# A change to a kernel

A Trainium2 kernel in raw Bass. Each change is traced through the code before it is run; then its result is given, and at the end why.

## The inputs

From the reference program:

~~~python
kernel_name = 'mk_adj_resnorm_d1_adj_r2_7b90ea'
_drawn_inputs = setup_inputs
def setup_inputs(seed: int=0):
    np.random.seed(seed)
    _w = jnp.asarray
    def _rec_inputs():
        import jax
        import jax.numpy as jnp
        _gk = jax.random.key(seed)
        x = -0.000929 + 1 * jax.random.normal(jax.random.fold_in(_gk, 1), (1354, 256), jnp.float32)
        _w = (1.0 + jnp.arange(1354, dtype=jnp.float32)) ** (-0.5)
        _w = _w / _w.mean()
        _pij = jnp.clip(0.0118168 * _w[:, None] * _w[None, :], 0.0, 1.0)
        _a = jax.random.uniform(jax.random.fold_in(_gk, 2), (1354, 1354)) < _pij
        _af = _a.astype(jnp.float32)
        _af = _af * jax.random.uniform(jax.random.fold_in(_gk, 3), (1354, 1354), jnp.float32, 0.05, 5.22011)
        adj = _af
        return (x, adj)
    x, adj = _rec_inputs()
    def _L0_gnn_setup():
        import jax, jax.numpy as jnp
        import numpy as np
        N = 1024
        HID = 256
        H = 8
        key = jax.random.key(seed)
        ks = jax.random.split(key, 8)
        x = jax.random.normal(ks[0], (N, HID), dtype=jnp.float32)
        sp = jax.random.normal(ks[1], (N, N), dtype=jnp.float32)
        zero_mask = jax.random.uniform(ks[2], (N, N)) < 0.2
        spatial_encoding = jnp.where(zero_mask, 0.0, sp)
        edge_encoding = jax.random.normal(ks[3], (N, N), dtype=jnp.float32)
        s = 1.0 / np.sqrt(HID)
        Wq = jax.random.normal(ks[4], (HID, HID * H), dtype=jnp.float32) * s
        Wk = jax.random.normal(ks[5], (HID, HID * H), dtype=jnp.float32) * s
        Wv = jax.random.normal(ks[6], (HID, HID * H), dtype=jnp.float32) * s
        Wout = jax.random.normal(ks[7], (HID * H, HID), dtype=jnp.float32) * (1.0 / np.sqrt(HID * H))
        return {'x': x, 'spatial_encoding': spatial_encoding, 'edge_encoding': edge_encoding, 'Wq': Wq, 'Wk': Wk, 'Wv': Wv, 'Wout': Wout}
    _L0_gnn_all = _L0_gnn_setup()
    _L0_gnn_in = {k: v for k, v in _L0_gnn_all.items() if k in ('Wq', 'Wk', 'Wv', 'Wout')}
    del _L0_gnn_all
    return {'x': x, 'adj': adj, 'L0_gnn_Wq': _L0_gnn_in['Wq'], 'L0_gnn_Wk': _L0_gnn_in['Wk'], 'L0_gnn_Wv': _L0_gnn_in['Wv'], 'L0_gnn_Wout': _L0_gnn_in['Wout']}
def setup_inputs(seed=0):
    import zlib
    import numpy as np
    out = dict(_drawn_inputs(seed))
    spreads = {}
    factors = {}
    for name, (base, spread) in spreads.items():
        noise = np.random.default_rng([zlib.crc32(name.encode()), seed]).standard_normal(out[name].shape)
        drawn = base * np.exp(spread * noise) if base else spread * noise
        out[name] = jnp.asarray(drawn.astype(out[name].dtype))
    for name, factor in factors.items():
        out[name] = (out[name] * factor).astype(out[name].dtype)
    return out
~~~

## The kernel

This version passes the check below. Parts that the changes do not touch are left out, as marked.

~~~python
import concourse.bass as bass
from concourse import mybir
from contextlib import ExitStack
FP32 = mybir.dt.float32
F32R = mybir.dt.float32r
BF16 = mybir.dt.bfloat16
ACT = mybir.ActivationFunctionType
ALU = mybir.AluOpType
N = 1354
D = 256
H = 8
P = 128
C = H
DC = D // P
TILES = -(-N // P)
NP = TILES * P
LAST = N - (TILES - 1) * P
PARTS = 3
STEP = (N - 1) // PARTS
WIN = STEP + 1
FLAT = N * C
BANK = 512
CG = 4
SQ = 32
BLOCKS = -(-N // SQ)
NB = BLOCKS * SQ
QK_SETS = 2 * DC * C // CG
USES = QK_SETS // 2
EARLY_X = -(-WIN // P)
LANDS = 4
BUFS = 3
EDGES = 3
TERMS = ((0, 0), (0, 1), (1, 0))
SPANS = ((0, 512), (512, 1024), (1024, N))
HALVES = ((0, 5), (5, TILES))
MASKED = 1e30
FLOOR = 1e6
NOFLOOR = 3e38
EPS = 1e-5
GROUPS = 5
FIRST = tuple(2 * P * j for j in range(GROUPS))
TOGETHER = (2, 2, 2, 2, 3)
WIDE = tuple(SQ * t for t in TOGETHER)
COLS = tuple(min(4 * w, N - f) for w, f in zip(WIDE, FIRST))
MOST = max(COLS)
SHUFFLE = 8 * 16
SHUFFLE_LAST = 8 * 16
def place(t):
    j = min(t // 2, GROUPS - 1)
    return j, t - 2 * j
def attended(i):
    h, t = i // TILES, i % TILES
    if t < 3:
        return GROUPS * h - 2, (0, 4, 8)[t], (4, 8, TILES)[t]
    return GROUPS * h + (t - 1) // 2 - 2, (HALVES[1][0], 0)[t % 2], (TILES, HALVES[0][1])[t % 2]
def begun(i):
    return attended(i)[0]
def program(nc, x, adj, wq, wk, wv, wout, y):
    kscr, qscr = (nc.dram_tensor(f"{n}_spill", (P, DC, FLAT), FP32, kind="Internal").ap() for n in "kq")
    vscr = nc.dram_tensor("v_spill", (FLAT, D), FP32, kind="Internal").ap()
    escr = nc.dram_tensor("e_spill", (TILES, P, N), FP32, kind="Internal").ap()
    base = -(-nc.sbuf_base // 32) * 32
    class Region:
        at = base
# ... lines 65 to 69 left out
        def put(self, name, shape, dt):
            size = 2 if dt == BF16 else 4
            for s in shape[1:]:
                size *= s
            size = -(-size // 32) * 32
            assert self.next + size <= self.end, name
            t = nc.alloc_sbuf_tensor_at(name, shape, dt, offset=self.next)
            self.next += size
            return t
        def again(self, skip=0):
            self.next = self.start + skip
            return self
    keep = Region(13312)
# ... lines 83 to 96 left out
    mv = keep.put("mv", [P, TILES, 2], FP32)
    std = keep.put("std", [P, TILES], FP32)
    rstd = keep.put("rstd", [P, TILES], FP32)
    r = Region(LANDS * C * D * 4)
    land = [r.put(f"land{b}", [P, C * D], FP32) for b in range(LANDS)]
    r.again()
    edge = [r.put(f"edge{b}", [P, N], FP32) for b in range(EDGES)]
    kraw = r.put("kraw", [P, DC, N], FP32)
    mark = r.next - r.start
# ... lines 106 to 116 left out
    xt2 = [r.put(f"xt_{s}", [P, DC, N], F32R) for s in ("hi", "lo")]
    wv2 = [r.put(f"wv_{s}", [P, DC, C * D], F32R) for s in ("hi", "lo")]
# ... lines 119 to 127 left out
    r.again()
    qraw = r.put("qraw", [P, DC, NP], FP32)
    vraw = r.put("vraw", [P, TILES, D], FP32)
    mark = r.next - r.start
    pt_lo_0 = r.put("pt_lo0", [P, TILES, MOST], F32R)
    wo2 = [r.put(f"wo_{s}", [P, DC, D], F32R) for s in ("hi", "lo")]
    wo_raw = r.put("wo_raw", [P, DC, D], FP32)
    r.again(mark)
    v_out = [r.put(f"v_out{b}", [P, C * D], FP32) for b in range(2)]
    r.again()
    z = r.put("z", [P, TILES, D], FP32)
    xrow = r.put("xrow", [P, TILES, D], FP32)
    pt_lo_t = [pt_lo_0, pt_lo_1]
    w2 = (wk2, wq2, wv2)
    with ExitStack() as ctx:
        ps = ctx.enter_context(nc.psum_tensor("ps", [P, 8 * BANK], FP32))
        sets = [ps[:, 4 * s * BANK:4 * (s + 1) * BANK].rearrange("p (c n) -> p c n", c=4) for s in range(2)]
# ... lines 145 to 150 left out
        PAIRS = ((0, 1), (2, 3), (4, 5), (6, 7), (8, 9), (10,))
        PAIR_BANK = (3, 0, 1, 2, 3, 0)
        PAIR_GROUP = (0, 1, 2, 3, 4, 4)
        def sem(name):
            return ctx.enter_context(nc.semaphore(name))
# ... lines 156 to 159 left out
        set_full = [sem(f"set_full{s}") for s in range(2)]
        set_free = [sem(f"set_free{s}") for s in range(2)]
        spilled = [sem(f"spilled{i}") for i in range(BUFS)]
        v_spilled = [sem(f"v_spilled{i}") for i in range(2)]
        e_loaded = [sem(f"e_loaded{b}") for b in range(EDGES)]
        e_stored = [sem(f"e_stored{b}") for b in range(EDGES)]
        edge_clear, absent_known, edge_ready = sem("edge_clear"), sem("absent_known"), sem("edge_ready")
        no_absent, floor_ready = sem("no_absent"), sem("floor_ready")
        consts, zeros_made, pads_done = sem("consts"), sem("zeros_made"), sem("pads_done")
        prob_clear, pt_clear = sem("prob_clear"), sem("pt_clear")
        k_loaded, q_loaded, v_loaded, wo_loaded = sem("k_loaded"), sem("q_loaded"), sem("v_loaded"), sem("wo_loaded")
        k_hi, k_lo, q_hi, q_ready = sem("k_hi"), sem("k_lo"), sem("q_hi"), sem("q_ready")
        v_hi, v_lo, wo_hi, wo_ready = sem("v_hi"), sem("v_lo"), sem("wo_hi"), sem("wo_ready")
# ... lines 173 to 182 left out
        def groups():
            for g in range(QK_SETS):
                m, dc, cg = g // 4, g // 2 % 2, g % 2
                yield m, dc, cg, g % 2, g // 2
        def buffer_of(part, m, dc):
            n = part * 2 * DC + m * DC + dc
            return n % BUFS, n // BUFS
        def pieces():
            half = C * D // 2
            cut = [(0, k, g * half, (g + 1) * half) for g in range(2) for k in range(DC)]
# ... lines 193 to 195 left out
        K_PIECES = 2 * DC
        PIECES = K_PIECES + 2 * DC
        SPILLS = PARTS * 2 * DC
        V_USE = [PARTS * USES + t // 2 for t in range(TILES)]
        SET_ENDS = [PARTS * USES + (TILES + 1) // 2, PARTS * USES + TILES // 2]
        EDGE_ORDER = [(n + EDGES) % TILES for n in range(TILES)]
        def edge_rows(t):
            j, s = place(t)
            for a in range(4):
                n0 = FIRST[j] + WIDE[j] * a + SQ * s
                if n0 < N:
                    yield a, n0, min(SQ, N - n0)
        E_IN = [0] * EDGES
# ... lines 209 to 212 left out
        def edge_buf(i):
            b = (i + EDGES - 1) % EDGES
            return b, E_IN[b] + 16 * (i // EDGES)
        def spilled_all(engine):
            for b in range(BUFS):
                engine.wait_ge(spilled[b], 16 * len(range(b, SPILLS, BUFS)))
        block = ctx.enter_context(nc.Block())
        @block.sync
        def _(sp):
# ... lines 222 to 230 left out
            def load_edges(n):
                t, b = EDGE_ORDER[n], n % EDGES
                sp.wait_ge(w_ready, PIECES)
                if n >= EDGES:
                    sp.wait_ge(e_stored[b], 16 * (n // EDGES))
                if t >= TILES - 2:
                    sp.wait_ge(edge_clear, t - TILES + 3)
                for a, n0, rows in edge_rows(t):
                    sp.dma_start(edge[b][SQ * a:SQ * a + rows, :], adj[n0:n0 + rows, :]).then_inc(e_loaded[b], 16)
            def store_edges(n):
                t, b = EDGE_ORDER[n], n % EDGES
                sp.wait_ge(edge_ready, n + 1)
                sp.dma_start(escr[t, :, :], edge[b][:, :]).then_inc(e_stored[b], 16)
            for part in range(PARTS):
                for m, dc, cg, s, u in groups():
                    if cg == 0:
                        continue
                    buf, use = buffer_of(part, m, dc)
                    step = STEP if part < PARTS - 1 else WIN
                    for s in range(2):
                        sp.wait_ge(set_free[s], part * USES + u + 1)
                    sp.dma_start((kscr, qscr)[m][:, dc, part * STEP * C:(part * STEP + step) * C],
                                 out_buf[buf][:, 0:step * C]).then_inc(spilled[buf], 16)
                    n = part * 2 * DC + m * DC + dc - 4
                    if n > 0:
                        store_edges(n - 1)
                    if n >= 0:
                        load_edges(n)
            n = SPILLS - 4
            for t in range(TILES):
                s = t % 2
                rows = min(P, N - t * P)
                sp.wait_ge(set_free[s], V_USE[t] + 1)
                sp.dma_start(vscr[t * P * C:(t * P + rows) * C, :].rearrange("(p c) d -> p (c d)", c=C),
                             v_out[s][0:rows, :]).then_inc(v_spilled[s], 16)
                if t < TILES - n:
                    store_edges(n + t - 1)
                    load_edges(n + t)
                if t == TILES - n:
                    store_edges(TILES - 1)
                if t == 2:
                    spilled_all(sp)
                    sp.dma_start(kraw[:, :, :], kscr[:, :, 0:N]).then_inc(k_loaded, 16)
                    sp.wait_ge(pads_done, 2)
                    sp.dma_start(qraw[:, :, 0:N], qscr[:, :, 0:N]).then_inc(q_loaded, 16)
            def load_values(h):
                sp.dma_start(vraw[:, 0:TILES - 1, :],
                             vscr[h * N:h * N + (TILES - 1) * P, :].rearrange("(k p) d -> p k d", p=P)
                             ).then_inc(v_loaded, 16)
                sp.dma_start(vraw[0:LAST, TILES - 1, :], vscr[h * N + (TILES - 1) * P:(h + 1) * N, :]
                             ).then_inc(v_loaded, 16)
            def load_wout(h):
                sp.dma_start(wo_raw[:, :, :], wout[h * D:(h + 1) * D, :].rearrange("(c p) n -> p c n", p=P)
                             ).then_inc(wo_loaded, 16)
            for s in range(2):
                sp.wait_ge(v_spilled[s], 16 * (V_USE[TILES - 2 + (TILES + s) % 2] - PARTS * USES + 1))
            load_values(0)
            load_wout(0)
            def shuffle(g):
                j = g % GROUPS
                src = turned[g % 2][:, 0:BLOCKS * WIDE[j]].rearrange("p (b w) -> p b w", w=WIDE[j])
                dst = pt_lo_t[g % 2][:, :, :].bitcast(FP32)
                sp.wait_ge(pt_clear, 2)
                if g >= 2:
                    sp.wait_ge(av_done, 2 * (g - 2) + 2)
                for a in range(2):
                    w = min(WIDE[j], COLS[j] - a * WIDE[j])
                    for q in range(4):
                        nb = len(range(q, BLOCKS, 4))
                        sp.dma_start(dst[SQ * q:SQ * q + SQ, 0:nb, a * WIDE[j]:a * WIDE[j] + w],
                                     src[SQ * a:SQ * a + SQ, q:BLOCKS:4, 0:w]).then_inc(moved[g % 2], 16)
            for b in range(EDGES):
                sp.wait_ge(e_stored[b], 16 * len(range(b, TILES, EDGES)))
            for i in range(H * TILES):
                h, t = i // TILES, i % TILES
                j, s = place(t)
                if i + EDGES < H * TILES:
                    b, _ = edge_buf(i + EDGES)
                    sp.wait_ge(biased, i + 1)
                    sp.dma_start(edge[b][:, :], escr[(i + EDGES) % TILES, :, :]).then_inc(e_loaded[b], 16)
                if t == 7 and h < H - 1:
                    sp.wait_ge(q_ready, TILES * (h + 1))
                    sp.dma_start(qraw[:, :, 0:N], qscr[:, :, (h + 1) * N:(h + 2) * N]).then_inc(q_loaded, 16)
                if s == TOGETHER[j] - 1:
                    sp.wait_ge(blocked, i + 1)
                    shuffle(GROUPS * h + j)
                if h < H - 1:
                    if t == 1:
                        sp.wait_ge(k_lo, 3 * (h + 1))
                        sp.dma_start(kraw[:, :, :], kscr[:, :, (h + 1) * N:(h + 2) * N]).then_inc(k_loaded, 16)
                    if t == 6:
                        sp.wait_ge(v_lo, 2 * (h + 1))
                        load_values(h + 1)
                    if t == 7:
                        sp.wait_ge(wo_ready, h + 1)
                        load_wout(h + 1)
# ... lines 327 to 331 left out
            for t in range(TILES):
                rows = min(P, N - t * P)
                sp.wait_ge(z_normed, t + 1)
                sp.dma_start(y[t * P:t * P + rows, :], z[0:rows, t, :]).then_inc(stored, 16)
            sp.wait_ge(stored, 16 * TILES)
        @block.gpsimd
        def _(pool):
# ... lines 339 to 363 left out
            def split_q(i):
                h, t = i // TILES, i % TILES
                j, s = place(t)
                b = i % 2
                src = qraw[:, :, FIRST[j]:FIRST[j] + 4 * WIDE[j]].rearrange("p c (a w) -> p c a w", a=4)[
                    :, :, :, SQ * s:SQ * s + SQ]
                hi, lo = (q[:, :, :].rearrange("p c (a w) -> p c a w", a=4) for q in q2[b])
                if t == 0:
                    pool.wait_ge(q_loaded, 16 * (h + 1))
                if i == 0:
                    pool.wait_ge(edge_ready, TILES)
                if i >= 2:
                    pool.wait_ge(scored, i - 1)
                nc.gpsimd.tensor_tensor(hi, src, zeros[:, :, :].rearrange("p c (a w) -> p c a w", a=4), ALU.add
                                        ).then_inc(q_hi, 1)
                pool.wait_ge(q_hi, i + 1)
                nc.gpsimd.tensor_tensor(lo, src, hi.bitcast(FP32), ALU.subtract).then_inc(q_ready, 1)
            def split_v(h, half):
                k0, k1 = HALVES[half]
                pool.wait_ge(v_hi, 2 * h + half + 1)
                nc.gpsimd.tensor_tensor(v2[1][:, k0:k1, :], vraw[:, k0:k1, :], v2[0][:, k0:k1, :].bitcast(FP32),
                                        ALU.subtract).then_inc(v_lo, 1)
            def split_wo(h):
                pool.wait_ge(wo_loaded, 16 * (h + 1))
                if h > 0:
                    pool.wait_ge(y_done, GROUPS * h)
                for c in range(DC):
                    nc.gpsimd.tensor_tensor(wo2[0][:, c, :], wo_raw[:, c, :],
                                            zeros[:, :, :].rearrange("p c n -> p (c n)"), ALU.add).then_inc(wo_hi, 1)
                pool.wait_ge(wo_hi, DC * (h + 1))
                nc.gpsimd.tensor_tensor(wo2[1][:, :, :], wo_raw[:, :, :], wo2[0][:, :, :].bitcast(FP32),
                                        ALU.subtract).then_inc(wo_ready, 1)
            split_q(0)
            split_q(1)
            for s in range(2):
                pool.wait_ge(v_spilled[s], 16 * (SET_ENDS[s] - PARTS * USES))
                pool.wait_ge(set_full[s], SET_ENDS[s])
            pool.wait_ge(q_ready, 2)
            for b in range(2):
                nc.gpsimd.memset(pt_lo_t[b][3 * SQ:P, TILES - 1, :].bitcast(FP32), 0.0).then_inc(pt_clear, 1)
            pool.wait_ge(pt_clear, 2)
            def shuffle_last(g):
                h, j = g // GROUPS, g % GROUPS
                src = turned[g % 2][:, 0:BLOCKS * WIDE[j]].rearrange("p (b w) -> p b w", w=WIDE[j])
                dst = pt_lo_t[g % 2][:, :, :].bitcast(FP32)
                pool.wait_ge(blocked, h * TILES + 2 * j + TOGETHER[j])
                pool.wait_ge(pt_clear, 2)
                if g >= 2:
                    pool.wait_ge(av_done, 2 * (g - 2) + 2)
                for a in (2, 3):
                    w = min(WIDE[j], COLS[j] - a * WIDE[j])
                    for q in range(4):
                        nb = len(range(q, BLOCKS, 4))
                        pool.dma_start(dst[SQ * q:SQ * q + SQ, 0:nb, a * WIDE[j]:a * WIDE[j] + w],
                                       src[SQ * a:SQ * a + SQ, q:BLOCKS:4, 0:w]).then_inc(moved_last[g % 2], 16)
            for i in range(H * TILES):
                h, t = i // TILES, i % TILES
                if i + 2 < H * TILES:
                    split_q(i + 2)
                if t % 2 == 0 and t < TILES - 1 and GROUPS * h + t // 2 > 0:
                    shuffle_last(GROUPS * h + t // 2 - 1)
                if t in (2, 3):
                    split_v(h, t - 2)
                if t == 4:
                    split_wo(h)
            shuffle_last(GROUPS * H - 1)
        @block.scalar
        def _(act):
            def split_x(i):
                n0, n1 = xt_nodes[i]
                act.wait_ge(x_turned, i + 1)
                nc.scalar.activation(xt2[0][:, :, n0:n1], xtp[i], ACT.Copy).then_inc(xt_hi, 1)
            split_x(0)
            for n, (m, k, c0, c1, b, use) in enumerate(pieces()):
# ... lines 438 to 443 left out
            for part in range(PARTS):
                for m, dc, cg, s, u in groups():
                    buf, use = buffer_of(part, m, dc)
                    act.wait_ge(set_full[s], part * USES + u + 1)
                    if use > 0:
                        act.wait_ge(spilled[buf], 16 * use)
                    nc.scalar.activation(
                        out_buf[buf][:, :].rearrange("p (i c) -> p i c", c=C)[:, :, CG * cg:CG * cg + CG],
                        sets[s][:, :, 0:WIN].rearrange("p c i -> p i c"), ACT.Copy,
                        scale=-0.5 * D ** -0.5 if m == 1 else 1.0).then_inc(set_free[s], 1)
            def split_k(h, c):
                n0, n1 = SPANS[c]
                act.wait_ge(k_loaded, 16 * (h + 1))
                if h > 0:
                    act.wait_ge(scored, TILES * h)
                nc.scalar.activation(k2[0][:, :, n0:n1], kraw[:, :, n0:n1], ACT.Copy).then_inc(k_hi, 1)
            spilled_all(act)
            for t in range(TILES):
                s, rows = t % 2, min(P, N - t * P)
                act.wait_ge(set_full[s], V_USE[t] + 1)
                if t >= 2:
                    act.wait_ge(v_spilled[s], 16 * (t // 2))
                nc.scalar.activation(v_out[s][0:rows, :].rearrange("p (c n) -> p c n", c=4), sets[s][0:rows, :, :],
                                     ACT.Copy).then_inc(set_free[s], 1)
                if t >= TILES - 3:
                    split_k(0, t - TILES + 3)
            act.wait_ge(consts, 3)
            def exp(i):
                b = i % 2
                act.wait_ge(biased, i + 1)
                nc.scalar.activation(prob[b][:, 0:N], prob[b][:, 0:N], ACT.Exp, bias=nmin[:, b:b + 1],
                                     scale=-1.0, accum_out=dsum[:, b:b + 1]).then_inc(exped, 1)
                nc.scalar.activation(eabs[:, b:b + 1], nmin[:, b:b + 1], ACT.Exp, bias=minus_floor[:, :]
                                     ).then_inc(guarded, 1)
            def normalise(i):
                b = i % 2
                act.wait_ge(rden_ready, i + 1)
                nc.scalar.activation(prob[b][:, 0:N], prob[b][:, 0:N], ACT.Copy, scale=rden[:, b:b + 1]
                                     ).then_inc(normed, 1)
            def high(g, half):
                k0, k1 = HALVES[half]
                c = COLS[g % GROUPS]
                act.wait_ge(moved[g % 2], SHUFFLE * (g // 2 + 1))
                act.wait_ge(moved_last[g % 2], SHUFFLE_LAST * (g // 2 + 1))
                if g > 0:
                    act.wait_ge(av_done, 2 * (g - 1) + half + 1)
                nc.scalar.activation(pt_hi_t[:, k0:k1, 0:c], pt_lo_t[g % 2][:, k0:k1, 0:c].bitcast(FP32), ACT.Copy
                                     ).then_inc(pt_hi, 1)
            def product_high(g):
                c = COLS[g % GROUPS]
                act.wait_ge(av_done, 2 * g + 2)
                if g > 0:
                    act.wait_ge(y_done, g)
                nc.scalar.activation(o2[0][:, :, 0:c], o_ps[:, :, 0:c], ACT.Copy).then_inc(o_hi, 1)
            def values_high(h, half):
                k0, k1 = HALVES[half]
                act.wait_ge(v_loaded, 32 * (h + 1))
                if h > 0:
                    act.wait_ge(av_done, 2 * (GROUPS * h - 1) + half + 1)
                else:
                    for s in range(2):
                        act.wait_ge(set_full[s], SET_ENDS[s])
                nc.scalar.activation(v2[0][:, k0:k1, :], vraw[:, k0:k1, :], ACT.Copy).then_inc(v_hi, 1)
            for i in range(H * TILES):
                h, t = i // TILES, i % TILES
# ... lines 509 to 512 left out
                if t == TILES - 1 and h < H - 1:
                    for c in range(3):
                        split_k(h + 1, c)
                exp(i)
                if t % 2 == 0 and t >= 2 and begun(i + 1) >= 0:
                    high(begun(i + 1), 0)
                normalise(i)
                if t % 2 == 0 and t >= 2 and begun(i) >= 0:
                    product_high(begun(i))
            g = GROUPS * H - 1
            high(g - 1, 1)
            product_high(g - 1)
            high(g, 0)
            high(g, 1)
            act.wait_ge(mean_done, TILES - 3)
            nc.scalar.activation(std[:, 0:TILES - 3], mv[:, 0:TILES - 3, 1], ACT.Sqrt, bias=eps[:, :]
                                 ).then_inc(std_done, 1)
            product_high(g)
            act.wait_ge(mean_done, TILES)
            nc.scalar.activation(std[:, TILES - 3:TILES], mv[:, TILES - 3:TILES, 1], ACT.Sqrt, bias=eps[:, :]
                                 ).then_inc(std_done, 1)
        @block.vector
        def _(dve):
# ... lines 536 to 567 left out
            def split_k(h, c):
                n0, n1 = SPANS[c]
                dve.wait_ge(k_hi, 3 * h + c + 1)
                nc.vector.tensor_tensor(k2[1][:, :, n0:n1], kraw[:, :, n0:n1], k2[0][:, :, n0:n1].bitcast(FP32),
                                        ALU.subtract).then_inc(k_lo, 1)
# ... lines 573 to 592 left out
            def turn_blocks(i):
                h, t = i // TILES, i % TILES
                j, s = place(t)
                g = GROUPS * h + j
                dst = turned[g % 2][:, 0:BLOCKS * WIDE[j]].rearrange("p (b w) -> p b w", w=WIDE[j])
                dve.wait_ge(normed, i + 1)
                if g >= 2:
                    dve.wait_ge(moved[g % 2], SHUFFLE * (g // 2))
                    dve.wait_ge(moved_last[g % 2], SHUFFLE_LAST * (g // 2))
                nc.vector.transpose(dst[:, :, SQ * s:SQ * s + SQ],
                                    prob[i % 2][:, :].rearrange("p (b w) -> p b w", w=SQ)).then_inc(blocked, 1)
            def low(g, half):
                k0, k1 = HALVES[half]
                c = COLS[g % GROUPS]
                dve.wait_ge(pt_hi, 2 * g + half + 1)
                p = pt_lo_t[g % 2][:, k0:k1, 0:c]
                nc.vector.tensor_tensor(p, p.bitcast(FP32), pt_hi_t[:, k0:k1, 0:c].bitcast(FP32), ALU.subtract
                                        ).then_inc(pt_lo, 1)
            def product_low(g):
                c = COLS[g % GROUPS]
                dve.wait_ge(o_hi, g + 1)
                nc.vector.tensor_tensor(o2[1][:, :, 0:c], o_ps[:, :, 0:c], o2[0][:, :, 0:c].bitcast(FP32),
                                        ALU.subtract).then_inc(o_lo, 1)
            def add(g):
                j = g % GROUPS
                n0, c = FIRST[j], COLS[j]
                dve.wait_ge(y_done, g + 1)
                to = acct[:, :, n0:n0 + c]
                if g < GROUPS:
                    nc.vector.tensor_copy(to, y_ps[:, :, 0:c]).then_inc(y_added, 1)
                else:
                    dve.wait_ge(y_added, g)
                    nc.vector.tensor_tensor(to, y_ps[:, :, 0:c], to, ALU.add).then_inc(y_added, 1)
            for c in range(3):
                split_k(0, c)
            for i in range(H * TILES):
# ... lines 629 to 632 left out
                        split_k(h + 1, c)
                if i > 0:
                    turn_blocks(i - 1)
                denominator(i)
                if (t == 0 or t % 2 == 1 and t >= 3) and begun(i) >= 0:
                    low(begun(i), 1)
                    if begun(i) > 0:
                        add(begun(i) - 1)
                if t % 2 == 0 and t >= 2:
                    if begun(i + 1) >= 0:
                        low(begun(i + 1), 0)
                    if begun(i) >= 0:
                        product_low(begun(i))
            def statistics(n):
                p = PAIRS[n]
                t0, t1 = p[0], p[-1] + 1
                bank = PAIR_BANK[n] * BANK
                dve.wait_ge(rows_turned, n + 1)
                if n == 0:
                    dve.wait_ge(x_again, 32)
                rows = min(P, N - t0 * P)
                nc.vector.tensor_tensor(z[0:rows, t0:t1, :],
                                        ps[0:rows, bank:bank + (t1 - t0) * D].rearrange("p (t d) -> p t d", d=D),
                                        xrow[0:rows, t0:t1, :], ALU.add).then_inc(z_made, 1)
                dve.wait_ge(z_made, n + 1)
                for t in p:
                    nc.vector.bn_stats(stats[0:rows, t, :], z[0:rows, t, :]).then_inc(stat_done, 1)
                    dve.wait_ge(stat_done, t + 1)
                    nc.vector.bn_aggr(mv[0:rows, t, :], stats[0:rows, t, :]).then_inc(mean_done, 1)
            def finish(n, t0, t1):
                dve.wait_ge(std_done, n + 1)
                nc.vector.reciprocal(rstd[:, t0:t1], std[:, t0:t1]).then_inc(rstd_done, 1)
                dve.wait_ge(rstd_done, n + 1)
                for t in range(t0, t1):
                    rows = min(P, N - t * P)
                    nc.vector.tensor_scalar(z[0:rows, t, :], z[0:rows, t, :], mv[0:rows, t, 0:1],
                                            rstd[0:rows, t:t + 1], ALU.subtract, ALU.mult).then_inc(z_normed, 1)
            g = GROUPS * H - 1
            turn_blocks(H * TILES - 1)
            low(g - 1, 1)
            add(g - 2)
            for n in range(3):
                statistics(n)
            product_low(g - 1)
            add(g - 1)
            statistics(3)
            low(g, 0)
            low(g, 1)
            finish(0, 0, TILES - 3)
            product_low(g)
            add(g)
# ... lines 684 to 687 left out
        def _(pe):
            pe.wait_ge(ident_made, 2)
            for i, tiles in enumerate((range(EARLY_X), range(EARLY_X, TILES))):
                if i == 0:
# ... lines 692 to 700 left out
            for part in range(PARTS):
                for m, dc, cg, s, u in groups():
# ... lines 703 to 706 left out
                    for k in range(DC):
                        if part == 0 and (m, dc) == (0, 0):
                            pe.wait_ge(w_ready, cg * DC + k + 1)
                        elif part == 0 and (dc, cg) == (0, 0):
                            pe.wait_ge(w_ready, K_PIECES + (m - 1) * DC + k + 1)
                        for c in range(CG):
                            col = (CG * cg + c) * D + dc * P
                            for n, (a, b) in enumerate(TERMS):
                                last = nc.tensor.matmul(sets[s][:, c, 0:WIN], w2[m][a][:, k, col:col + P],
                                                        xt2[b][:, k, part * STEP:part * STEP + WIN],
                                                        start=k == 0 and n == 0, stop=k == DC - 1 and n == 2)
                    last.then_inc(set_full[s], 1)
            pe.wait_ge(w_ready, PIECES)
            for t in range(TILES):
                s, rows = t % 2, min(P, N - t * P)
                pe.wait_ge(set_free[s], V_USE[t])
                for c in range(CG):
                    for n, (k, (a, b)) in enumerate((k, ab) for k in range(DC) for ab in TERMS):
                        last = nc.tensor.matmul(sets[s][0:rows, c, :], xt2[a][:, k, t * P:t * P + rows],
                                                wv2[b][:, k, c * BANK:(c + 1) * BANK], start=n == 0, stop=n == 5)
                last.then_inc(set_full[s], 1)
            def scores(i):
                h, t = i // TILES, i % TILES
                pe.wait_ge(q_ready, i + 1)
                if i == 0:
                    pe.wait_ge(set_free[0], SET_ENDS[0])
                else:
                    pe.wait_ge(biased, i)
                for c, (n0, n1) in enumerate(SPANS):
                    if t == 0:
                        pe.wait_ge(k_lo, 3 * h + c + 1)
                    for n, (dc, (a, b)) in enumerate((dc, ab) for dc in range(DC) for ab in TERMS):
                        last = nc.tensor.matmul(score[:, n0:n1], q2[i % 2][a][:, dc, :], k2[b][:, dc, n0:n1],
                                                start=n == 0, stop=n == 5)
                last.then_inc(scored, 1)
            def attend(g, k0, k1):
                h, c = g // GROUPS, COLS[g % GROUPS]
                if k0 == 0:
                    if g == 0:
                        pe.wait_ge(set_free[1], SET_ENDS[1])
                    else:
                        pe.wait_ge(o_lo, g)
                for k in range(k0, k1):
                    for half in range(2):
                        if k == max(k0, HALVES[half][0]) and k < HALVES[half][1]:
                            pe.wait_ge(v_lo, 2 * h + half + 1)
                            pe.wait_ge(pt_lo, 2 * g + half + 1)
                    rows = min(P, N - k * P)
                    high, low = (p[0:rows, k, 0:c] for p in (pt_hi_t, pt_lo_t[g % 2]))
                    for d in range(DC):
                        for n, (a, p) in enumerate(((0, high), (0, low), (1, high))):
                            last = nc.tensor.matmul(o_ps[:, d, 0:c], v2[a][0:rows, k, d * P:(d + 1) * P], p,
                                                    start=k == 0 and n == 0, stop=k == TILES - 1 and n == 2)
                    if k + 1 in (HALVES[0][1], TILES):
                        last.then_inc(av_done, 1)
            def project(g):
                h, c = g // GROUPS, COLS[g % GROUPS]
                pe.wait_ge(o_lo, g + 1)
                pe.wait_ge(wo_ready, h + 1)
                if g > 0:
                    pe.wait_ge(y_added, g)
                for e in range(DC):
                    for n, (d, (a, b)) in enumerate((d, ab) for d in range(DC) for ab in TERMS):
                        last = nc.tensor.matmul(y_ps[:, e, 0:c], wo2[a][:, d, e * P:(e + 1) * P], o2[b][:, d, 0:c],
                                                start=n == 0, stop=n == 5)
                last.then_inc(y_done, 1)
            def rows_back(n):
                bank = PAIR_BANK[n] * BANK
                pe.wait_ge(y_added, GROUPS * (H - 1) + PAIR_GROUP[n] + 1)
                if n < 4:
                    pe.wait_ge(biased, H * TILES)
                else:
                    pe.wait_ge(z_made, n - 3)
                for at, t in enumerate(PAIRS[n]):
                    rows = min(P, N - t * P)
                    for e in range(DC):
                        last = nc.tensor.transpose(ps[0:rows, bank + at * D + e * P:bank + at * D + (e + 1) * P],
                                                   acct[:, e, t * P:t * P + rows], ident[:, :])
                last.then_inc(rows_turned, 1)
            for i in range(H * TILES):
                g, k0, k1 = attended(i)
                scores(i)
                if k0 == 0 and g > 0:
                    project(g - 1)
                if g >= 0:
                    attend(g, k0, k1)
# ... lines 793 to 795 left out
            for n in range(3):
                rows_back(n)
            project(g - 1)
            rows_back(3)
            attend(g, 0, TILES)
            project(g)
            for n in (4, 5):
                rows_back(n)
def kernel(x, adj, L0_gnn_Wq, L0_gnn_Wk, L0_gnn_Wv, L0_gnn_Wout):
# ... lines 805 to 809 left out
    for name, a in (("x", x), ("adj", adj), ("wq", L0_gnn_Wq), ("wk", L0_gnn_Wk), ("wv", L0_gnn_Wv),
# ... lines 811 to 813 left out
        args.append(nc.dram_tensor("in_" + name, a.shape, mybir.dt.from_np(a.dtype), kind="ExternalInput").ap())
    args.append(nc.dram_tensor("out_y", (N, D), FP32, kind="ExternalOutput").ap())
# ... lines 816 to 818 left out
~~~

## The check

Each version is built for the chip and then run in the instruction-level simulator with its race detector on. The run must end, and the outputs must be finite and agree with the reference within bounds. A version can fail by a data race, a semaphore race, a deadlock, NaN or inf, wrong values, a read of memory that it has not written, or a refusal by the build. The simulator fills memory that was never written with NaN and refuses most reads of bytes that still belong to an earlier tile.

## Change 1, to the kernel above

~~~diff
--- before.py
+++ after.py
@@ -30,6 +30,7 @@
 LANDS = 4
 BUFS = 3
 EDGES = 3
+V_BUFS = 5
 TERMS = ((0, 0), (0, 1), (1, 0))
 SPANS = ((0, 512), (512, 1024), (1024, N))
 HALVES = ((0, 5), (5, TILES))
@@ -37,6 +38,9 @@
 FLOOR = 1e6
 NOFLOOR = 3e38
 EPS = 1e-5
+V_FIRST = (0, 1, 2, 3)
+V_BEHIND = ((4, 5), (6, 7), (8,), (9, 10))
+V_PIECES = CG * TILES
 GROUPS = 5
 FIRST = tuple(2 * P * j for j in range(GROUPS))
 TOGETHER = (2, 2, 2, 2, 3)
@@ -97,6 +101,9 @@
     mv = keep.put("mv", [P, TILES, 2], FP32)
     std = keep.put("std", [P, TILES], FP32)
     rstd = keep.put("rstd", [P, TILES], FP32)
+    keep.again()
+    v_out = [keep.put(f"v_out{b}", [P, BANK], FP32) for b in range(V_BUFS)]
+    assert keep.next <= keep.start + 4 * DC * N
     r = Region(LANDS * C * D * 4)
     land = [r.put(f"land{b}", [P, C * D], FP32) for b in range(LANDS)]
     r.again()
@@ -128,12 +135,9 @@
     r.again()
     qraw = r.put("qraw", [P, DC, NP], FP32)
     vraw = r.put("vraw", [P, TILES, D], FP32)
-    mark = r.next - r.start
     pt_lo_0 = r.put("pt_lo0", [P, TILES, MOST], F32R)
     wo2 = [r.put(f"wo_{s}", [P, DC, D], F32R) for s in ("hi", "lo")]
     wo_raw = r.put("wo_raw", [P, DC, D], FP32)
-    r.again(mark)
-    v_out = [r.put(f"v_out{b}", [P, C * D], FP32) for b in range(2)]
     r.again()
     z = r.put("z", [P, TILES, D], FP32)
     xrow = r.put("xrow", [P, TILES, D], FP32)
@@ -160,7 +164,8 @@
         set_full = [sem(f"set_full{s}") for s in range(2)]
         set_free = [sem(f"set_free{s}") for s in range(2)]
         spilled = [sem(f"spilled{i}") for i in range(BUFS)]
-        v_spilled = [sem(f"v_spilled{i}") for i in range(2)]
+        v_full, v_free = sem("v_full"), sem("v_free")
+        v_spilled = [sem(f"v_spilled{i}") for i in range(V_BUFS)]
         e_loaded = [sem(f"e_loaded{b}") for b in range(EDGES)]
         e_stored = [sem(f"e_stored{b}") for b in range(EDGES)]
         edge_clear, absent_known, edge_ready = sem("edge_clear"), sem("absent_known"), sem("edge_ready")
@@ -196,8 +201,11 @@
         K_PIECES = 2 * DC
         PIECES = K_PIECES + 2 * DC
         SPILLS = PARTS * 2 * DC
-        V_USE = [PARTS * USES + t // 2 for t in range(TILES)]
-        SET_ENDS = [PARTS * USES + (TILES + 1) // 2, PARTS * USES + TILES // 2]
+        def v_pieces(t):
+            return range(CG * t, CG * t + CG)
+        def values_spilled(engine, pieces):
+            for b in range(V_BUFS):
+                engine.wait_ge(v_spilled[b], 16 * len(range(b, pieces, V_BUFS)))
         EDGE_ORDER = [(n + EDGES) % TILES for n in range(TILES)]
         def edge_rows(t):
             j, s = place(t)
@@ -241,6 +249,8 @@
                 t, b = EDGE_ORDER[n], n % EDGES
                 sp.wait_ge(edge_ready, n + 1)
                 sp.dma_start(escr[t, :, :], edge[b][:, :]).then_inc(e_stored[b], 16)
+            for n in range(2):
+                load_edges(n)
             for part in range(PARTS):
                 for m, dc, cg, s, u in groups():
                     if cg == 0:
@@ -251,28 +261,24 @@
                         sp.wait_ge(set_free[s], part * USES + u + 1)
                     sp.dma_start((kscr, qscr)[m][:, dc, part * STEP * C:(part * STEP + step) * C],
                                  out_buf[buf][:, 0:step * C]).then_inc(spilled[buf], 16)
-                    n = part * 2 * DC + m * DC + dc - 4
-                    if n > 0:
-                        store_edges(n - 1)
+                    n = part * 2 * DC + m * DC + dc - 1
                     if n >= 0:
-                        load_edges(n)
-            n = SPILLS - 4
-            for t in range(TILES):
-                s = t % 2
+                        store_edges(n)
+                        if n + 2 < TILES:
+                            load_edges(n + 2)
+            def store_values(t):
                 rows = min(P, N - t * P)
-                sp.wait_ge(set_free[s], V_USE[t] + 1)
-                sp.dma_start(vscr[t * P * C:(t * P + rows) * C, :].rearrange("(p c) d -> p (c d)", c=C),
-                             v_out[s][0:rows, :]).then_inc(v_spilled[s], 16)
-                if t < TILES - n:
-                    store_edges(n + t - 1)
-                    load_edges(n + t)
-                if t == TILES - n:
-                    store_edges(TILES - 1)
-                if t == 2:
-                    spilled_all(sp)
-                    sp.dma_start(kraw[:, :, :], kscr[:, :, 0:N]).then_inc(k_loaded, 16)
-                    sp.wait_ge(pads_done, 2)
-                    sp.dma_start(qraw[:, :, 0:N], qscr[:, :, 0:N]).then_inc(q_loaded, 16)
+                to = vscr[t * P * C:(t * P + rows) * C, :].rearrange("(p c e) d -> p c (e d)", c=CG, e=C // CG)
+                for c, n in enumerate(v_pieces(t)):
+                    sp.wait_ge(v_free, n + 1)
+                    sp.dma_start(to[:, c, :], v_out[n % V_BUFS][0:rows, :]).then_inc(v_spilled[n % V_BUFS], 16)
+            store_values(0)
+            spilled_all(sp)
+            sp.dma_start(kraw[:, :, :], kscr[:, :, 0:N]).then_inc(k_loaded, 16)
+            sp.wait_ge(pads_done, 2)
+            sp.dma_start(qraw[:, :, 0:N], qscr[:, :, 0:N]).then_inc(q_loaded, 16)
+            for t in V_FIRST[1:]:
+                store_values(t)
             def load_values(h):
                 sp.dma_start(vraw[:, 0:TILES - 1, :],
                              vscr[h * N:h * N + (TILES - 1) * P, :].rearrange("(k p) d -> p k d", p=P)
@@ -282,15 +288,14 @@
             def load_wout(h):
                 sp.dma_start(wo_raw[:, :, :], wout[h * D:(h + 1) * D, :].rearrange("(c p) n -> p c n", p=P)
                              ).then_inc(wo_loaded, 16)
-            for s in range(2):
-                sp.wait_ge(v_spilled[s], 16 * (V_USE[TILES - 2 + (TILES + s) % 2] - PARTS * USES + 1))
+            values_spilled(sp, CG * 2)
             load_values(0)
             load_wout(0)
             def shuffle(g):
                 j = g % GROUPS
                 src = turned[g % 2][:, 0:BLOCKS * WIDE[j]].rearrange("p (b w) -> p b w", w=WIDE[j])
                 dst = pt_lo_t[g % 2][:, :, :].bitcast(FP32)
-                sp.wait_ge(pt_clear, 2)
+                sp.wait_ge(pt_clear, min(g, 1) + 1)
                 if g >= 2:
                     sp.wait_ge(av_done, 2 * (g - 2) + 2)
                 for a in range(2):
@@ -308,6 +313,9 @@
                     b, _ = edge_buf(i + EDGES)
                     sp.wait_ge(biased, i + 1)
                     sp.dma_start(edge[b][:, :], escr[(i + EDGES) % TILES, :, :]).then_inc(e_loaded[b], 16)
+                if i < len(V_BEHIND):
+                    for n in V_BEHIND[i]:
+                        store_values(n)
                 if t == 7 and h < H - 1:
                     sp.wait_ge(q_ready, TILES * (h + 1))
                     sp.dma_start(qraw[:, :, 0:N], qscr[:, :, (h + 1) * N:(h + 2) * N]).then_inc(q_loaded, 16)
@@ -320,6 +328,8 @@
                         sp.dma_start(kraw[:, :, :], kscr[:, :, (h + 1) * N:(h + 2) * N]).then_inc(k_loaded, 16)
                     if t == 6:
                         sp.wait_ge(v_lo, 2 * (h + 1))
+                        if h == 0:
+                            values_spilled(sp, V_PIECES)
                         load_values(h + 1)
                     if t == 7:
                         sp.wait_ge(wo_ready, h + 1)
@@ -395,19 +405,15 @@
                                         ALU.subtract).then_inc(wo_ready, 1)
             split_q(0)
             split_q(1)
-            for s in range(2):
-                pool.wait_ge(v_spilled[s], 16 * (SET_ENDS[s] - PARTS * USES))
-                pool.wait_ge(set_full[s], SET_ENDS[s])
             pool.wait_ge(q_ready, 2)
-            for b in range(2):
-                nc.gpsimd.memset(pt_lo_t[b][3 * SQ:P, TILES - 1, :].bitcast(FP32), 0.0).then_inc(pt_clear, 1)
-            pool.wait_ge(pt_clear, 2)
+            nc.gpsimd.memset(pt_lo_t[0][3 * SQ:P, TILES - 1, :].bitcast(FP32), 0.0).then_inc(pt_clear, 1)
+            pool.wait_ge(pt_clear, 1)
             def shuffle_last(g):
                 h, j = g // GROUPS, g % GROUPS
                 src = turned[g % 2][:, 0:BLOCKS * WIDE[j]].rearrange("p (b w) -> p b w", w=WIDE[j])
                 dst = pt_lo_t[g % 2][:, :, :].bitcast(FP32)
                 pool.wait_ge(blocked, h * TILES + 2 * j + TOGETHER[j])
-                pool.wait_ge(pt_clear, 2)
+                pool.wait_ge(pt_clear, min(g, 1) + 1)
                 if g >= 2:
                     pool.wait_ge(av_done, 2 * (g - 2) + 2)
                 for a in (2, 3):
@@ -418,14 +424,19 @@
                                        src[SQ * a:SQ * a + SQ, q:BLOCKS:4, 0:w]).then_inc(moved_last[g % 2], 16)
             for i in range(H * TILES):
                 h, t = i // TILES, i % TILES
+                if i == len(V_BEHIND):
+                    pool.wait_ge(v_full, V_PIECES)
+                    pool.wait_ge(q_ready, i + 2)
+                    nc.gpsimd.memset(pt_lo_t[1][3 * SQ:P, TILES - 1, :].bitcast(FP32), 0.0).then_inc(pt_clear, 1)
+                    pool.wait_ge(pt_clear, 2)
                 if i + 2 < H * TILES:
                     split_q(i + 2)
+                if t in (4, 5):
+                    split_v(h, t - 4)
+                if t == 5:
+                    split_wo(h)
                 if t % 2 == 0 and t < TILES - 1 and GROUPS * h + t // 2 > 0:
                     shuffle_last(GROUPS * h + t // 2 - 1)
-                if t in (2, 3):
-                    split_v(h, t - 2)
-                if t == 4:
-                    split_wo(h)
             shuffle_last(GROUPS * H - 1)
         @block.scalar
         def _(act):
@@ -457,16 +468,20 @@
                 if h > 0:
                     act.wait_ge(scored, TILES * h)
                 nc.scalar.activation(k2[0][:, :, n0:n1], kraw[:, :, n0:n1], ACT.Copy).then_inc(k_hi, 1)
-            spilled_all(act)
-            for t in range(TILES):
-                s, rows = t % 2, min(P, N - t * P)
-                act.wait_ge(set_full[s], V_USE[t] + 1)
-                if t >= 2:
-                    act.wait_ge(v_spilled[s], 16 * (t // 2))
-                nc.scalar.activation(v_out[s][0:rows, :].rearrange("p (c n) -> p c n", c=4), sets[s][0:rows, :, :],
-                                     ACT.Copy).then_inc(set_free[s], 1)
-                if t >= TILES - 3:
-                    split_k(0, t - TILES + 3)
+            def evacuate(n):
+                rows, bank = min(P, N - n // CG * P), n if n < 4 else 4 + n % 4
+                act.wait_ge(v_full, n + 1)
+                if n >= V_BUFS:
+                    act.wait_ge(v_spilled[n % V_BUFS], 16 * (n // V_BUFS))
+                nc.scalar.activation(v_out[n % V_BUFS][0:rows, :], ps[0:rows, bank * BANK:(bank + 1) * BANK], ACT.Copy
+                                     ).then_inc(v_free, 1)
+            first = [n for t in V_FIRST for n in v_pieces(t)]
+            for n in first[:-4]:
+                evacuate(n)
+            for n in first[-4:]:
+                if n - first[-4] < 3:
+                    split_k(0, n - first[-4])
+                evacuate(n)
             act.wait_ge(consts, 3)
             def exp(i):
                 b = i % 2
@@ -501,8 +516,7 @@
                 if h > 0:
                     act.wait_ge(av_done, 2 * (GROUPS * h - 1) + half + 1)
                 else:
-                    for s in range(2):
-                        act.wait_ge(set_full[s], SET_ENDS[s])
+                    act.wait_ge(v_full, V_PIECES)
                 nc.scalar.activation(v2[0][:, k0:k1, :], vraw[:, k0:k1, :], ACT.Copy).then_inc(v_hi, 1)
             for i in range(H * TILES):
                 h, t = i // TILES, i % TILES
@@ -513,12 +527,21 @@
                 if t == TILES - 1 and h < H - 1:
                     for c in range(3):
                         split_k(h + 1, c)
+                behind = [n for t0 in V_BEHIND[i] for n in v_pieces(t0)] if i < len(V_BEHIND) else []
+                for n in behind[:1]:
+                    evacuate(n)
                 exp(i)
+                for n in behind[1:3]:
+                    evacuate(n)
+                if t in (2, TILES - 1) and begun(i) >= 0:
+                    product_high(begun(i))
                 if t % 2 == 0 and t >= 2 and begun(i + 1) >= 0:
                     high(begun(i + 1), 0)
                 normalise(i)
-                if t % 2 == 0 and t >= 2 and begun(i) >= 0:
+                if t in (4, 6, 8) and begun(i) >= 0:
                     product_high(begun(i))
+                for n in behind[3:]:
+                    evacuate(n)
             g = GROUPS * H - 1
             high(g - 1, 1)
             product_high(g - 1)
@@ -618,6 +641,8 @@
                 n0, c = FIRST[j], COLS[j]
                 dve.wait_ge(y_done, g + 1)
                 to = acct[:, :, n0:n0 + c]
+                if g == 0:
+                    values_spilled(dve, V_PIECES)
                 if g < GROUPS:
                     nc.vector.tensor_copy(to, y_ps[:, :, 0:c]).then_inc(y_added, 1)
                 else:
@@ -633,16 +658,19 @@
                         split_k(h + 1, c)
                 if i > 0:
                     turn_blocks(i - 1)
+                if t == TILES - 1 and begun(i) >= 0:
+                    product_low(begun(i))
                 denominator(i)
                 if (t == 0 or t % 2 == 1 and t >= 3) and begun(i) >= 0:
                     low(begun(i), 1)
                     if begun(i) > 0:
                         add(begun(i) - 1)
-                if t % 2 == 0 and t >= 2:
-                    if begun(i + 1) >= 0:
-                        low(begun(i + 1), 0)
-                    if begun(i) >= 0:
-                        product_low(begun(i))
+                if t == 2 and begun(i) >= 0:
+                    product_low(begun(i))
+                if t % 2 == 0 and t >= 2 and begun(i + 1) >= 0:
+                    low(begun(i + 1), 0)
+                if t in (4, 6, 8) and begun(i) >= 0:
+                    product_low(begun(i))
             def statistics(n):
                 p = PAIRS[n]
                 t0, t1 = p[0], p[-1] + 1
@@ -671,13 +699,12 @@
             turn_blocks(H * TILES - 1)
             low(g - 1, 1)
             add(g - 2)
-            for n in range(3):
+            product_low(g - 1)
+            low(g, 0)
+            add(g - 1)
+            low(g, 1)
+            for n in range(4):
                 statistics(n)
-            product_low(g - 1)
-            add(g - 1)
-            statistics(3)
-            low(g, 0)
-            low(g, 1)
             finish(0, 0, TILES - 3)
             product_low(g)
             add(g)
@@ -716,20 +743,27 @@
                                                         xt2[b][:, k, part * STEP:part * STEP + WIN],
                                                         start=k == 0 and n == 0, stop=k == DC - 1 and n == 2)
                     last.then_inc(set_full[s], 1)
+            def values(t):
+                rows = min(P, N - t * P)
+                for c, n in enumerate(v_pieces(t)):
+                    bank = n if n < 4 else 4 + n % 4
+                    if n in (0, 4):
+                        pe.wait_ge(set_free[n // 4], PARTS * USES)
+                    if n >= 8:
+                        pe.wait_ge(v_free, n - 3)
+                    for m, (k, (a, b)) in enumerate((k, ab) for k in range(DC) for ab in TERMS):
+                        last = nc.tensor.matmul(ps[0:rows, bank * BANK:(bank + 1) * BANK],
+                                                xt2[a][:, k, t * P:t * P + rows],
+                                                wv2[b][:, k, c * BANK:(c + 1) * BANK], start=m == 0, stop=m == 5)
+                    last.then_inc(v_full, 1)
             pe.wait_ge(w_ready, PIECES)
-            for t in range(TILES):
-                s, rows = t % 2, min(P, N - t * P)
-                pe.wait_ge(set_free[s], V_USE[t])
-                for c in range(CG):
-                    for n, (k, (a, b)) in enumerate((k, ab) for k in range(DC) for ab in TERMS):
-                        last = nc.tensor.matmul(sets[s][0:rows, c, :], xt2[a][:, k, t * P:t * P + rows],
-                                                wv2[b][:, k, c * BANK:(c + 1) * BANK], start=n == 0, stop=n == 5)
-                last.then_inc(set_full[s], 1)
+            for t in V_FIRST:
+                values(t)
             def scores(i):
                 h, t = i // TILES, i % TILES
                 pe.wait_ge(q_ready, i + 1)
                 if i == 0:
-                    pe.wait_ge(set_free[0], SET_ENDS[0])
+                    pe.wait_ge(v_free, CG)
                 else:
                     pe.wait_ge(biased, i)
                 for c, (n0, n1) in enumerate(SPANS):
@@ -743,7 +777,7 @@
                 h, c = g // GROUPS, COLS[g % GROUPS]
                 if k0 == 0:
                     if g == 0:
-                        pe.wait_ge(set_free[1], SET_ENDS[1])
+                        pe.wait_ge(v_free, V_PIECES)
                     else:
                         pe.wait_ge(o_lo, g)
                 for k in range(k0, k1):
@@ -786,6 +820,9 @@
             for i in range(H * TILES):
                 g, k0, k1 = attended(i)
                 scores(i)
+                if i < len(V_BEHIND):
+                    for t in V_BEHIND[i]:
+                        values(t)
                 if k0 == 0 and g > 0:
                     project(g - 1)
                 if g >= 0:
@@ -796,8 +833,9 @@
             for n in range(3):
                 rows_back(n)
             project(g - 1)
+            attend(g, 0, HALVES[0][1])
             rows_back(3)
-            attend(g, 0, TILES)
+            attend(g, HALVES[1][0], TILES)
             project(g)
             for n in (4, 5):
                 rows_back(n)
~~~

### Trace

1. The diff in order.
- Constants: `V_BUFS = 5`, `V_FIRST`, `V_BEHIND`, `V_PIECES = 44`.
- `v_out` becomes five `[P, BANK]` buffers at the start of `keep`; the old pair behind `vraw` goes.
- New `v_full`, `v_free`, and five `v_spilled`; `V_USE` and `SET_ENDS` go.
- SP: edge loads start earlier, value stores go by piece, `pt_clear` thresholds change, and tiles 4 to 10 are stored inside the head loop.
- Pool: `pt_lo_t[1]` is cleared at i=4, `split_v`/`split_wo` move to t=4,5, and `shuffle_last` follows them.
- ACT: `evacuate(n)` on banks 0-3, then 4-7; `product_high` moves at t=2 and t=10.
- DVE: `add(0)` waits for all spills, `product_low` moves, and the tail is reordered.
- PE: `values(t)` partly inside the loop, new waits in `scores` and `attend`, and the last attend is split around `rows_back(3)`.

2. Space. `v_out` takes 5*2048 = 10240 bytes, and the assert allows 4*2*1354 = 10832, which is the size of a `[P, DC, N]` FP32 tile such as `acct`. The first lines of `keep` are left out, but the bound matches `acct`. Its first writer is `add(0)`, which runs `values_spilled(dve, V_PIECES)` first. The region of `qraw` and `vraw` ends at 11264+11264+14528+4096+2048 = 43200 bytes, and those tiles were laid out the same way before. No growth.

3. Is the PSUM rotation ordered? Pieces 0-3 use banks 0-3 after `set_free[0]` reaches 12, and pieces 4-7 use banks 4-7 after `set_free[1]` reaches 12. Piece 8 uses bank 4 and waits `v_free` 5, so piece 4 has been read. Piece 23 uses bank 7 and waits 20 (piece 19, bank 7). Piece 43 waits 40 (piece 39, bank 7). `scores(0)` waits `v_free` 4 before banks 0-2. `attend(0)` waits 44. Each matmul group opens with `m == 0` in its own bank, so no open group loses its written bits.

4. Buffers and DMA counts. `evacuate(n)` waits `16 * (n // 5)` on `v_spilled[n % 5]`: piece 5 needs store 0, piece 21 needs store 16 (64), piece 43 needs store 38 (128). Only one store per semaphore is in flight, so the Trainium skill's DMA page warning about two transfers filling one count does not bite. The last tile has 74 rows; a full 16 still arrives.

5. The DRAM view. `"(p c e) d -> p c (e d)"` with c=4, e=2 gives 512 columns per piece, matching `wv2[..., c * BANK:(c + 1) * BANK]`. `load_values(0)` reads rows 0 to 1353, within tiles 0 and 1 (2048 rows); it waits for 8 pieces: 32,32,32,16,16. Head 1 needs further tiles, and its load at i=6 waits for all 44.

6. Edges. Prologue loads 0,1; the twelve spill steps give n=-1..10, so stores are 0..10 and loads reach 10. Load 3 (n=1) waits `e_stored[0]` 16, and store 0 was issued at n=0. Load 7 waits `e_stored[1]` 32 with store 4 issued. Does the early load hit live landing buffers? `sp.wait_ge(w_ready, PIECES)` closes that. ACT walks its pieces before any spill evacuation, so SP waiting there holds nothing back in the printed lines. `pieces` is partly left out.

7. Removed waits. ACT lost `spilled_all`, since `v_out` left that region; `split_k` still waits `k_loaded`, issued after `spilled_all(sp)`. Pool's `pt_lo_t[0]` memset now follows `q_ready` 2, which follows `q_loaded`, issued after every spill landed. `pt_lo_t[1]` and `v2` wait `v_full` 44. `pt_hi_t` is first written by `high(0, 0)` at ACT i=4, after all evacuations.

8. Do `prob` or `turned` overlay `xt2`/`wv2`, which PE still reads through i=3? The allocation lines are left out. By size, `xt2` plus `wv2` is 54432 bytes and `pt_hi_t`, `pt_lo_1`, `v2` take about 51.6 KB, which leaves too little for `turned` (16512 each). No fault shows.

9. Can the interleaving deadlock? i=0: PE runs `scores(0)`, pieces 16-23, the last needing `v_free` 20. ACT does 16, `exp(0)`, 17, 18, `normalise(0)`, 19-23. `normalise(0)` needs `denominator(0)`, which does not need `scores(1)`. Evacuation 21 needs store 16, issued by SP after `biased` 1. i=1 repeats with 24-31. i=2 has 32-35. i=3: ACT ends with piece 43, needing store 38; SP stores tiles 9 and 10 before `shuffle(1)`, which waits `pt_clear` 2. Pool gives that at i=4 after `v_full` 44, and its `q_ready` 6 wait is met by its own `split_q(5)`.

10. `values_high(0, half)` now waits `v_full` 44. If called on ACT at t<=3 it would block evacuations 40 onward. The calling lines are left out; the pool's `split_v` at t=4,5 suggests t=4,5, where ACT has evacuated everything. PE first needs `v_lo` 1 at i=5, after `scores(5)`, so pool's `split_q(7)` can pass before `split_v(h, 1)`.

11. Moved products. t=10: ACT `product_high(5h+2)` needs the second half attended after `scores` of that trip; DVE `product_low` then precedes `denominator`, and ACT's `normalise` comes after both. t=2: `product_high(5h-2)` needs `attend(.., 8, 11)`, whose `low(.., 1)` ran at t=0. `split_wo(h)` waits `y_done` 5h, from `project(5h-1)` at t=5, which itself needs `wo_ready` only up to h. No cycle.

12. Tail, g=39. DVE `product_low(38)` needs ACT `product_high(38)`; `low(39, 0)` follows `high(39, 0)` (`av_done` 77). PE `project(38)` needs `o_lo` 39 and `y_added` 38, then `attend(39, 0, 5)` needs `pt_lo` 79, and `rows_back(3)` needs `y_added` 39 from `add(38)`. Four `statistics` give `mean_done` 8 for the first Sqrt. `rows_back(3)` writes bank 2, leaving the open `o_ps` group alone because `attend` restarts only at k == 0.

13. Weighing. No printed line yields a fault. The riskiest new access is `v_out` in `keep`, closed by `values_spilled(dve, V_PIECES)` before `add(0)`; the remaining doubt is the unseen `values_high` call and unseen overlays. The forecast is that the version passes.

Verdict before the run: it passes the check (chance of passing: 84 in 100).

### Result

The version passed the check. It also gave the right result on a Trainium2 chip.

## Why change 1 passed

A near version failed with a data race:

~~~text
RaceCondition: Serialization hazard (Pool instruction with Q7 core 6 writing SBUF partitions 96-111 then Pool instruction with Q7 core 0 writing SBUF partitions 96-111): the earlier instruction is Pool instruction #37 and engine Pool is only synchronized with Pool instructions through #28 when the current instruction issues; two Q7 cores both reading, or both writing, the same 16 SBUF partitions at the same time can corrupt data and hang the Pool engine (seen on trn2 hardware). Make the Pool engine wait for the earlier instruction's completion before it issues the current one.
Earlier instruction:
[cut]
~~~

From that version to this one:

~~~diff
--- before.py
+++ after.py
@@ -425,5 +425,5 @@
             for i in range(H * TILES):
                 h, t = i // TILES, i % TILES
-                if i == len(V_BEHIND) - 1:
+                if i == len(V_BEHIND):
                     pool.wait_ge(v_full, V_PIECES)
                     pool.wait_ge(q_ready, i + 2)
@@ -432,10 +432,10 @@
                 if i + 2 < H * TILES:
                     split_q(i + 2)
+                if t in (4, 5):
+                    split_v(h, t - 4)
+                if t == 5:
+                    split_wo(h)
                 if t % 2 == 0 and t < TILES - 1 and GROUPS * h + t // 2 > 0:
                     shuffle_last(GROUPS * h + t // 2 - 1)
-                if t in (2, 3):
-                    split_v(h, t - 2)
-                if t == 4:
-                    split_wo(h)
             shuffle_last(GROUPS * H - 1)
         @block.scalar
~~~

The easiest place to break was the late clear of `pt_lo_t[1]`. Its operand starts at partition 96, so Q7 core 0 writes partitions 96-111. A Pool instruction over all 128 partitions writes the same ones with core 6. The rule is in the message: Pool must wait for the earlier instruction's completion. The Trainium skill's GPSIMD page agrees that consecutive Pool instructions are no barrier between cores; its measured case is a stale read, and the message adds two writes.

In the near version the clear sat at i=3 behind `pool.wait_ge(q_ready, i + 2)`, that is 5, which covers up to `split_q(4)`. After that, trip 2 had issued the eight DMAs of `shuffle_last(0)` and then `split_v(0, 0)`, whose `v_lo` Pool never awaited. Likely these are #28, the DMAs, and #37: 28+8+1=37.

Here the clear is at i=4 and the wait is 6, met by `split_q(5)`. Trip 3 issues nothing on Pool after it, and `split_v` now starts in trip 4, behind the clear. `pool.wait_ge(pt_clear, 2)` then guards `split_q(6)`. The first clear has the same protection from `pool.wait_ge(q_ready, 2)` and `pool.wait_ge(pt_clear, 1)`.

The trace in hindsight. The forecast was right, but no step tested which Q7 cores write the cleared partitions. Step 9 came nearest, using "its `q_ready` 6 wait" only against deadlock; step 13 ranked `v_out` as riskiest.

Step 10 is false in "would block evacuations 40 onward": before piece 40, piece 39 is also evacuated after `normalise(3)`, and a call at the top of trip 3 would block from 36.

Step 12 gives "because `attend` restarts only at k == 0" as protection for the open group. What matters is that `rows_back(3)` writes bank 2, and the banks of `o_ps` are left out.

Steps 2, 6, 8 and 10 rest partly on left-out lines. The pass settles their doubts about overlays, landing buffers and the `values_high` call for this version.

To carry over. When a Pool instruction starting above partition 0 is moved among full-height Pool instructions, list every Pool compute instruction issued since the last one that an earlier wait covers, and check that the awaited semaphore covers each one that touches the same 16 partitions through another core.
